# A change to a kernel

A Trainium2 kernel in raw Bass. Each change is traced through the code before it is run; then its result is given, and at the end why.

## The inputs

From the reference program:

~~~python
kernel_name = 'mk_conv_preact_d1_conv_nchw768_fd60a1'
_drawn_inputs = setup_inputs
def setup_inputs(seed: int = 0):
    np.random.seed(seed)
    _w = jnp.asarray
    def _rec_inputs():
        import jax
        import jax.numpy as jnp
        _gk = jax.random.key(seed)
        x = -0.0001538 + 1 * jax.random.normal(jax.random.fold_in(_gk, 1), (8, 768, 32, 32), jnp.float32)
        return x
    x = _rec_inputs()
    def _L0_conv_setup():
        import jax, jax.numpy as jnp
        import numpy as np
        N_HEADS = 12
        D_EMBED = 768
        D_HEAD = D_EMBED // N_HEADS
        key = jax.random.key(seed)
        k1, k2, k3, k4, k5 = jax.random.split(key, 5)
        b, c, h, w = (8, D_EMBED, 32, 32)
        scale = 1.0 / np.sqrt(D_EMBED)
        return {'x': jax.random.normal(k1, (b, c, h, w), dtype=jnp.float32), 'in_proj_w': jax.random.normal(k2, (3 * D_EMBED, D_EMBED), dtype=jnp.float32) * scale, 'in_proj_b': jax.random.normal(k3, (3 * D_EMBED,), dtype=jnp.float32) * 0.02, 'out_proj_w': jax.random.normal(k4, (D_EMBED, D_EMBED), dtype=jnp.float32) * scale, 'out_proj_b': jax.random.normal(k5, (D_EMBED,), dtype=jnp.float32) * 0.02}
    _L0_conv_all = _L0_conv_setup()
    _L0_conv_in = {k: v for k, v in _L0_conv_all.items() if k in ('in_proj_w', 'in_proj_b', 'out_proj_w', 'out_proj_b', )}
    del _L0_conv_all
    return {
        "x": x,
        "L0_conv_in_proj_w": _L0_conv_in["in_proj_w"],
        "L0_conv_in_proj_b": _L0_conv_in["in_proj_b"],
        "L0_conv_out_proj_w": _L0_conv_in["out_proj_w"],
        "L0_conv_out_proj_b": _L0_conv_in["out_proj_b"],
    }
def setup_inputs(seed=0):
    import zlib
    import numpy as np
    out = dict(_drawn_inputs(seed))
    spreads = {}
    factors = {'L0_conv_in_proj_b': 2.841, 'L0_conv_out_proj_b': 2.783}
    for name, (base, spread) in spreads.items():
        noise = np.random.default_rng([zlib.crc32(name.encode()), seed]).standard_normal(out[name].shape)
        drawn = base * np.exp(spread * noise) if base else spread * noise
        out[name] = jnp.asarray(drawn.astype(out[name].dtype))
    for name, factor in factors.items():
        out[name] = (out[name] * factor).astype(out[name].dtype)
    return out
~~~

## The kernel

This version passes the check below. Parts that the changes do not touch are left out, as marked.

~~~python
from contextlib import ExitStack
import concourse.bass as bass
from concourse import mybir
F32 = mybir.dt.float32
F32R = mybir.dt.float32r
ALU = mybir.AluOpType
ACT = mybir.ActivationFunctionType
AX_X = mybir.AxisListType.X
P = 128
HALF = 512
D = 64
GROUPS = 32
GN_EPS = 1e-5
SCALE = 0.125
def conv_attention_kernel(nc, x, w_all, b_qkv, b_out, group_mean, out):
    B, C, S = x.shape
    CT = C // P
    PAIRS = C // P
    KT = S // P
    NH = S // HALF
    STEPS = 2 * KT
    N = B * PAIRS
    HEADS = 2 * N
    TILES = N * STEPS
    UNIT = CT * P
    LAG = 2
    PARTS = PAIRS - 2
    PART = CT * NH // PARTS
    STAT_STEPS = (0, 1, 5)
# ... lines 30 to 44 stand in the diff
        return slice(i * HALF, (i + 1) * HALF)
    slots = {}
    chains = [("qk", 0, 0, 0), ("qk", 0, 0, 1), ("v", 0, 0, 0), ("v", 0, 0, 1), ("qk", 0, 1, 0)]
    for n in range(N):
        b, pair = divmod(n, PAIRS)
        outs = [("out", b - 1, *divmod(2 * pair + e, CT)) if b else None for e in range(2)]
        vs = [("v", n + 1, 0, i) if n + 1 < N else None for i in range(2)]
        mid, late = (outs, vs) if pair == PAIRS - 1 else (vs, outs)
        more = n + 1 < N
# ... lines 54 to 56 left out
    chains += [("out", B - 1, *divmod(c, CT)) for c in range(OUTS)]
    number = {c: k for k, c in enumerate(chains)}
    bank_of = {c: (0, 1, 0, 1, 1)[k] for k, c in enumerate(chains[0:5])}
    ends = {c: -1 for c in chains[0:5]}
    for n in range(N):
        for e, c in enumerate(slots[n]):
            if c:
                bank_of[c] = e % 2
                ends[c] = STEPS * n + 2 * e + 1
    nth = {}
    for kind in ("qk", "v", "out"):
        nth.update({c: k + 1 for k, c in enumerate([c for c in chains if c[0] == kind])})
# ... lines 69 to 71 left out
    for n in range(PAIRS - 1, N):
        b, pair = divmod(n, PAIRS)
        if pair < PAIRS - 1:
            w2_loads.append(out_chain(b - 1, 2 * pair + 1))
        elif n + 1 < N:
            w2_loads.append(("v", n + 1))
        if b and pair == PAIRS - 2:
            w2_loads.append(out_chain(b - 1, 2 * PAIRS - 1))
        elif n + 2 < N:
            w2_loads.append(("v", n + 2))
    def turn_step(n):
        return 14 if n % PAIRS == PAIRS - 1 else 6
# ... lines 84 to 90 left out
    def unit_of(s):
        n, g = divmod(s, STEPS)
        return unit_no.get(UNIT_STEPS[g](n)) if g in UNIT_STEPS and n < PAIRS else None
    def added(s):
        return s // KT * (KT - 1) + s % KT if s >= 0 else 0
    with ExitStack() as ctx:
        def sb(name, shape, dt=F32):
            return ctx.enter_context(nc.sbuf_tensor(name, shape, dt))
        def ps(name, shape):
            return ctx.enter_context(nc.psum_tensor(name, shape, F32))
        def sem(name):
            return ctx.enter_context(nc.semaphore(name))
        xs = sb("xs", [P, 3, S])
        xh = sb("xh", [P, CT, S], F32R)
        xl = sb("xl", [P, CT, S], F32R)
        wqk = [sb(f"wqk_{x}", [P, CT, P], F32R) for x in ("h", "l")]
        w1 = [sb(f"w1_{x}", [P, CT, P], F32R) for x in ("h", "l")]
        w2 = [sb(f"w2_{x}", [P, CT, P], F32R) for x in ("h", "l")]
        qa = sb("qa", [P, 2, S], F32R)
        ka = sb("ka", [P, 2, S], F32R)
        qb = sb("qb", [P, 2, S], F32R)
        kb = sb("kb", [P, 2, S], F32R)
        v = sb("v", [P, 2, KT, 2, P], F32R)
        work = sb("work", [P, CT, S])
        p_f = work[:, 0:2, :]
        v_t = work[:, 2, :]
        o_n = work[:, 3, :].rearrange("p (i s) -> p i s", i=NH)
        rcp = work[:, 4, :].rearrange("p (i s) -> p i s", i=NH)
        xr = work[:, 5, :].rearrange("p (i s) -> p i s", i=2)
        ph = sb("ph", [P, PH, S], F32R)
# ... lines 121 to 133 stand in the diff
        st = sb("st", [P, CT * NH, 6])
        mv = sb("mv", [P, 2])
        g_nmean = sb("g_nmean", [P, 1])
        g_diff = sb("g_diff", [P, 1])
        g_sq = sb("g_sq", [P, 1])
        g_var = sb("g_var", [P, 1])
        g_rstd = sb("g_rstd", [P, 1])
        minus_half = sb("minus_half", [P, 1])
        ps_s = ps("ps_s", [P, S])
        ps_m = ps("ps_m", [P, S])
# ... lines 144 to 149 stand in the diff
        w_lo_done = sem("w_lo_done")
        w_stored = {name: sem(f"w_stored_{name}") for name in ("qk", "v", "wo")}
        x0_in = [sem(f"x0_in{j}") for j in range(CT)]
        wqk_in = sem("wqk_in")
        w1_in = sem("w1_in")
        w2_in = sem("w2_in")
        xs_in = [sem(f"xs_in{i}") for i in range(3)]
        part_in = sem("part_in")
        xr_in = [sem(f"xr_in{i}") for i in range(2)]
        stored = [sem(f"stored{i}") for i in range(2)]
        o_spilled = sem("o_spilled")
        o_in = sem("o_in")
# ... lines 162 to 168 stand in the diff
        stats_done = sem("stats_done")
        gn_step = sem("gn_step")
        gn_rstd = sem("gn_rstd")
        mean_ready = sem("mean_ready")
        mean_read = sem("mean_read")
        x_cent = sem("x_cent")
        x_cent_odd = sem("x_cent_odd")
# ... lines 176 to 183 left out
        v_hi = sem("v_hi")
        v_lo = sem("v_lo")
        max_ready = sem("max_ready")
        max_done = sem("max_done")
        scores = sem("scores")
        p_exp = sem("p_exp")
        p_hi = sem("p_hi")
# ... lines 191 to 196 stand in the diff
        o_added = sem("o_added")
        o_norm = sem("o_norm")
        o_hi = sem("o_hi")
        o_lo = sem("o_lo")
        y_done = sem("y_done")
        block = ctx.enter_context(nc.Block())
        def wait(eng, s, value):
            if value > 0:
                eng.wait_ge(s, value)
# ... lines 206 to 218 left out
        def in_unit(t, x):
            return t.rearrange("p (j t d) -> p j t d", t=2, d=D)[:, :, x, :]
# ... lines 221 to 224 left out
        tail_o = [[ohs, ols], [t[:, 0:CT // 2, :].rearrange("p j s -> p (j s)").rearrange("p (k s) -> p k s", s=HALF)
# ... lines 226 to 229 left out
        tail_bank = [ps_c[0][:], ps_c[1][:], ps_m[:, 0:HALF], ps_m[:, HALF:], ps_s[:, 0:HALF], ps_s[:, HALF:]]
        spare = [xs[:, k // 2, half_of(k % 2)] for k in range(CT)] + [p_f[:, k // 2, half_of(k % 2)] for k in range(4)] + [
            xr[:, e, :] for e in range(2)]
        def turn_bank(n, i):
            return ps_o[:, half_of(i)] if n == 0 else ps_c[0][:]
# ... lines 235 to 237 left out
        def _(sp):
            def load_slot(b, j):
                sp.dma_start(xs[:, j % 3, :], x_dram[b, :, j, :]).then_inc(xs_in[j % 3], 16)
            def load_raw(u):
                name, n, h = units[u]
                first = {"qk": h, "v": 2, "wo": 3}[name] * UNIT
                sp.dma_start(raw_unit(u), w_all[n][:, first:first + UNIT]).then_inc(w_raw_in[u % 2], 16)
# ... lines 245 to 253 left out
                if u + 1 < len(units):
                    load_raw(u + 1)
            def load_unit(tiles, u, done):
                for t, d in zip(tiles, (w_hi_dram, w_lo_dram)):
                    sp.dma_start(t[:].bitcast(F32), d[u].rearrange("p (j n) -> p j n", j=CT)).then_inc(done, 16)
            def load_out_unit(tiles, j, done):
# ... lines 260 to 274 stand in the diff
                b, half, j = o[1:]
                wait(sp, stored[e], 16 * ((nth[o] - 1) // 2))
                sp.dma_start(xr[:, e, :], x_dram[b, :, j, half_of(half)]).then_inc(xr_in[e], 16)
            def spill(n, i):
                sp.wait_ge(o_hi, NH * n + i + 1)
                sp.wait_ge(o_lo, NH * n + i + 1)
# ... lines 281 to 283 left out
                for k, t in enumerate(tiles):
                    src = o_dram[b * PAIRS + pairs.start:b * PAIRS + pairs.stop, half, k]
                    sp.dma_start(t[:, pairs, :].bitcast(F32), src.rearrange("k p s -> p k s")).then_inc(done, 16)
            def store(e, o):
                b, half, j = o[1:]
                sp.wait_ge(y_done, nth[o])
# ... lines 290 to 296 stand in the diff
                sp.dma_start(ball[:, u:u + 1], b_qkv[u]).then_inc(consts_in, 16)
            sp.dma_start(bout[:], b_out).then_inc(consts_in, 16)
            store_unit(0)
            load_raw(2)
            store_unit(1)
            load_raw(3)
            store_unit(2)
            turn_max(0)
# ... lines 305 to 307 left out
            for n in range(N):
                b, pair = divmod(n, PAIRS)
                outs = [out_chain(b - 1, 2 * pair + e) for e in range(2)] if b else []
                tail = pair == PAIRS - 1
# ... lines 312 to 316 left out
                if PAIRS <= n + 1 < N:
# ... lines 318 to 324 left out
                if n == N - 1:
# ... lines 326 to 328 left out
                    for j in range(CT):
                        sp.dma_start(spare[j], x_dram[b, :, j, half_of(0)]).then_inc(tail_x_in[0], 16)
                if tail and n + 1 < N:
# ... lines 332 to 336 left out
                if tail and n + 1 < N:
# ... lines 338 to 343 left out
                if tail and n + 1 < N:
# ... lines 345 to 356 left out
                turn_max(2 * n + 1)
                if b and pair == 0:
# ... lines 359 to 364 left out
                if tail:
                    sp.wait_ge(o_spilled, 32 * NH * n)
                    load_o(b, 0, slice(0, PAIRS - 1), (ohs, ols), o_in)
                    if n == N - 1:
                        load_o(b, 1, slice(0, PAIRS - 1), tail_o[1], tail_o_in)
                if b + 1 < B and pair == PARTS:
                    sp.wait_ge(stats_done, CT + (b + 1) * PARTS)
# ... lines 372 to 374 left out
                if PAIRS <= n + 1 < N:
# ... lines 376 to 383 left out
                if b and pair == PAIRS - 2:
# ... lines 385 to 387 left out
                elif PAIRS <= n + 1 and n + 2 < N:
# ... lines 389 to 392 left out
                if n + 1 < N:
                    turn_max(2 * n + 2)
                if b and pair == PAIRS // 2 - 1:
                    sp.wait_ge(chain_done, number[outs[1]] + 1)
                    load_o(b - 1, 1, slice(0, PAIRS), (ohs, ols), o_in)
                if b + 1 < B and pair < PARTS:
                    sp.wait_ge(x_lo, (b + 1) * CT)
                    sp.wait_ge(stats_done, CT + b * PARTS + pair)
                    src = x_dram[b + 1].rearrange("p j s -> p (j s)")[:, pair * PART * HALF:(pair + 1) * PART * HALF]
                    sp.dma_start(xs[:].rearrange("p r s -> p (r s)")[:, 0:PART * HALF], src).then_inc(part_in, 16)
            spread_rcp(HEADS - 1)
            for e in range(2):
                sp.wait_ge(stored[e], 16 * (B - 1) * OUTS // 2)
            sp.wait_ge(p_lo, TILES)
            sp.wait_ge(p_sum, added(TILES - 1))
            for j in range(CT):
                sp.dma_start(spare[CT + j], x_dram[B - 1, :, j, half_of(1)]).then_inc(tail_x_in[1], 16)
            for c in range(OUTS):
                half, j = divmod(c, CT)
                o = out_chain(B - 1, c)
                sp.wait_ge(y_done, nth[o])
                sp.dma_start(out_dram[B - 1, :, j, half_of(half)], spare[c]).then_inc(stored[c % 2], 16)
            for e in range(2):
# ... lines 416 to 431 stand in the diff
            def duplicate(c):
                name, n, h, i = c
                k = 2 * (nth[c] - 1)
                pool.wait_ge(qk_hi, k + 2)
                nc.gpsimd.tensor_copy(qa[D:P, h, half_of(i)], qa[0:D, h, half_of(i)]).then_inc(qk_dup, 1)
# ... lines 437 to 450 stand in the diff
                n, g = divmod(s, STEPS)
                b, pair = divmod(n, PAIRS)
                if g % 2 == 0:
# ... lines 454 to 463 stand in the diff
                nc.gpsimd.tensor_tensor(pl[:, s % 2, :], p_f[:, s % 2, :], ph[:, s % PH, :].bitcast(F32), ALU.subtract).then_inc(p_lo, 1)
# ... lines 465 to 470 stand in the diff
        def _(act):
            def split_high(u):
                act.wait_ge(w_raw_in[u % 2], 16 * (u // 2 + 1))
                unit_free(act, u)
                high, raw = flat(unit_tiles(u)[0]), raw_unit(u)
                if units[u][0] == "qk":
                    nc.scalar.activation(in_unit(high, 0), in_unit(raw, 0), ACT.Copy, scale=SCALE)
# ... lines 478 to 480 left out
            def centre(b, j):
                act.wait_ge(mean_read, b + 1)
                if b:
                    act.wait_ge(xs_in[j % 3], 16 * (2 * (b - 1) + j // 3 + 1))
                nc.scalar.activation(x_slot(b, j), x_slot(b, j), ACT.Identity, bias=g_nmean[:]).then_inc(x_cent, 1)
            def normalise_hi(b, j):
                act.wait_ge(gn_rstd, b + 1)
# ... lines 488 to 494 left out
                nc.scalar.activation(xh[:, j, :], x_slot(b, j), ACT.Copy, scale=g_rstd[:]).then_inc(x_hi, 1)
            def read_chain(c):
                name, n, h, i = c
                if name == "qk":
                    act.wait_ge(chain_done, number[c] + 1)
                    bank = ps_c[bank_of[c]]
                    col = 3 * (n % PAIRS) + h
                    for rows, dst in ((slice(0, D), qa), (slice(D, P), ka)):
                        nc.scalar.activation(dst[rows, h, half_of(i)], bank[rows, :], ACT.Identity,
                                             bias=ball[rows, col:col + 1]).then_inc(qk_hi, 1)
                elif name == "v":
                    act.wait_ge(chain_done, number[c] + 1)
                    if i == 0:
                        wait(act, v_turned, NH * n)
                    bank = ps_c[bank_of[c]]
                    col = 3 * (n % PAIRS) + 2
                    nc.scalar.activation(v_t[:, half_of(i)], bank[:], ACT.Identity, bias=ball[:, col:col + 1]).then_inc(v_read, 1)
            def v_high(n, i):
                act.wait_ge(v_turned, NH * n + i + 1)
                wait(act, pv, STEPS * (n - 1))
                nc.scalar.activation(v[:, n % 2, i * KT // 2:(i + 1) * KT // 2, :, 0:D],
                                     turn_bank(n, i).rearrange("p (t h d) -> p t h d", h=2, d=D), ACT.Copy).then_inc(v_hi, 1)
            def o_high(n, i, high):
                act.wait_ge(o_norm, 2 * n + 2)
                if n < N - 1:
                    wait(act, o_spilled, 32 * (NH * n + i))
                nc.scalar.activation(high, o_n[:, i, :], ACT.Copy).then_inc(o_hi, 1)
            split_high(0)
            split_high(1)
            for j in range(0, CT, 2):
                centre(0, j)
# ... lines 526 to 532 stand in the diff
            for c in chains[2:4]:
                read_chain(c)
            for i in range(NH):
                v_high(0, i)
            split_high(3)
            for s in range(TILES + 2):
                n, g = divmod(s, STEPS)
                b, pair = divmod(n, PAIRS)
                hd, t = divmod(s, KT)
                for i in range(NH):
                    m, at = divmod(s - 1 - i, STEPS)
                    if m >= 0 and m + 1 < N and at == turn_step(m):
                        v_high(m + 1, i)
                if g % 2 == 0 and s < TILES:
# ... lines 547 to 549 left out
                if s < TILES:
                    act.wait_ge(scores, s + 1)
                    wait(act, p_lo, s - 1)
                    wait(act, p_sum, added(s - 1 if s % KT == 2 else s - 2))
                    nc.scalar.activation(p_f[:, s % 2, :], ps_s[:], ACT.Exp).then_inc(p_exp, 1)
                    act.wait_ge(p_exp, s + 1)
                    wait(act, pv, s - 2)
                    nc.scalar.activation(ph[:, s % PH, :], p_f[:, s % 2, :], ACT.Copy).then_inc(p_hi, 1)
                if hd and t == 1:
                    first = D * ((hd - 1) % 2)
                    act.wait_ge(pv, s - 1)
                    if first == 0:
                        wait(act, o_lo, NH * (hd // 2))
                    nc.scalar.activation(o_n[first:first + D, :, :].rearrange("p i s -> p (i s)"), ps_o[D - first:P - first, :],
                                         ACT.Copy).then_inc(bot, 1)
                if s < TILES and n and g in (5, 7):
                    o_high(n - 1, g // 7, oh[:])
                if s < TILES and b + 1 < B and pair == PAIRS - 1:
# ... lines 568 to 571 left out
                if s < TILES and unit_of(s) is not None:
                    split_high(unit_of(s))
            for i in range(NH):
                o_high(N - 1, i, tail_last[0][:, i, :])
        @block.vector
        def _(dve):
            def statistics(b, c, src):
                return nc.vector.bn_stats(st[:, c, :], src)
            def average(b):
                dve.wait_ge(stats_done, CT + b * PARTS)
                nc.vector.bn_aggr(mv[:], st[:]).then_inc(gn_step, 1)
            def read_mean(b):
                dve.wait_ge(mean_ready, 2 * b + 1)
                nc.vector.tensor_scalar(g_nmean[:], ps_m[:, 0:1], -1.0, None, ALU.mult).then_inc(mean_read, 1)
                dve.wait_ge(mean_read, b + 1)
                nc.vector.tensor_tensor(g_diff[:], mv[:, 0:1], g_nmean[:], ALU.add).then_inc(gn_step, 1)
                dve.wait_ge(gn_step, 4 * b + 2)
                nc.vector.scalar_tensor_tensor(g_sq[:], g_diff[:], g_diff[:], mv[:, 1:2], ALU.mult, ALU.add).then_inc(gn_step, 1)
            def read_var(b):
                dve.wait_ge(mean_ready, 2 * b + 2)
                nc.vector.tensor_scalar(g_var[:], ps_m[:, 0:1], GN_EPS, None, ALU.add).then_inc(gn_step, 1)
            def normalise_lo(b, j):
                dve.wait_ge(x_hi, b * CT + j + 1)
                nc.vector.scalar_tensor_tensor(xl[:, j, :], x_slot(b, j), g_rstd[:], xh[:, j, :].bitcast(F32),
                                               ALU.mult, ALU.subtract).then_inc(x_lo, 1)
            def read_chain(c):
                name, n, h, i = c
                bank = ps_c[bank_of[c]]
                if name == "qk":
                    col = 3 * (n % PAIRS) + h
                    dve.wait_ge(qk_hi, 2 * nth[c] - 1)
                    nc.vector.scalar_tensor_tensor(qb[0:D, h, half_of(i)], bank[0:D, :], ball[0:D, col:col + 1],
                                                   qa[0:D, h, half_of(i)].bitcast(F32), ALU.add, ALU.subtract)
                    dve.wait_ge(qk_hi, 2 * nth[c])
                    nc.vector.scalar_tensor_tensor(ka[0:D, h, half_of(i)], bank[D:P, :], ball[D:P, col:col + 1],
                                                   ka[D:P, h, half_of(i)].bitcast(F32), ALU.add, ALU.subtract).then_inc(qk_read, 1)
                elif name == "out":
# ... lines 609 to 611 left out
                    nc.vector.scalar_tensor_tensor(xr[:, e, :], bank[:], bout[:, j:j + 1], xr[:, e, :],
                                                   ALU.add, ALU.add).then_inc(y_done, 1)
            def v_low(n, i):
                dve.wait_ge(v_hi, NH * n + i + 1)
                part = v[:, n % 2, i * KT // 2:(i + 1) * KT // 2, :, :]
                nc.vector.tensor_tensor(part[:, :, :, D:P], turn_bank(n, i).rearrange("p (t h d) -> p t h d", h=2, d=D),
                                        part[:, :, :, 0:D].bitcast(F32), ALU.subtract).then_inc(v_lo, 1)
            def split_low(u):
                dve.wait_ge(w_hi_done, u + 1)
                (high, low), raw = [flat(t) for t in unit_tiles(u)], raw_unit(u)
                high = high.bitcast(F32)
                if units[u][0] == "qk":
                    nc.vector.scalar_tensor_tensor(in_unit(low, 0), in_unit(raw, 0), SCALE, in_unit(high, 0), ALU.mult, ALU.subtract)
                    nc.vector.tensor_tensor(in_unit(low, 1), in_unit(raw, 1), in_unit(high, 1), ALU.subtract).then_inc(w_lo_done, 1)
                else:
                    nc.vector.tensor_tensor(low, raw, high, ALU.subtract).then_inc(w_lo_done, 1)
# ... lines 628 to 633 stand in the diff
                    last = statistics(0, j * NH + k, x_slot(0, j)[:, half_of(k)])
                last.then_inc(stats_done, 1)
            average(0)
            read_mean(0)
            read_var(0)
            for j in range(1, CT, 2):
                nc.vector.tensor_scalar(x_slot(0, j), x_slot(0, j), g_nmean[:], None, ALU.add).then_inc(x_cent_odd, 1)
            split_low(0)
            for j in range(CT):
# ... lines 643 to 649 stand in the diff
                maximum(0, m, (ps_m, ps_s)[m % 2])
            for i in range(NH):
                v_low(0, i)
# ... lines 653 to 667 stand in the diff
                        v_low(m + 1, i)
                if last and 2 <= g < 2 + CT:
                    normalise_lo(b + 1, g - 2)
                if b + 1 < B and pair == PARTS and g == 8:
                    read_mean(b + 1)
                if b + 1 < B and pair == PARTS and g == 10:
                    read_var(b + 1)
                if g % 2 == 0 and s < TILES:
                    c = slots[n][g // 2 - 1] if g else slots[n - 1][7] if n else chains[4]
                    if c:
                        read_chain(c)
                maxes = MAXES.get(t, ()) if hd + 1 < HEADS else ()
                if maxes:
                    maximum(hd + 1, maxes[0], ps_m)
# ... lines 682 to 688 stand in the diff
                                            ALU.add).then_inc(p_sum, 1)
                if len(maxes) > 1:
                    maximum(hd + 1, maxes[1], ps_m)
                first = D * ((hd - 1) % 2)
                o_rows = o_n[first:first + D, :, :].rearrange("p i s -> p (i s)")
# ... lines 694 to 704 stand in the diff
                    k = STAT_STEPS.index(g)
                    if k == 0:
                        dve.wait_ge(part_in, (b * PARTS + pair) * 16)
                    done = statistics(b + 1, (pair - 1) * PART + k, xs[:].rearrange("p r s -> p (r s)")[:, half_of(k)])
                    if k == PART - 1:
                        done.then_inc(stats_done, 1)
                if s < TILES and b + 1 < B and pair == PARTS and g == 6:
                    average(b + 1)
            for c in range(OUTS):
                half, j = divmod(c, CT)
                o = out_chain(B - 1, c)
                dve.wait_ge(tail_x_in[half], 16 * CT)
                dve.wait_ge(chain_done, number[o] + 1)
                nc.vector.scalar_tensor_tensor(spare[c], tail_bank[j], bout[:, j:j + 1], spare[c],
# ... lines 719 to 726 stand in the diff
                                 start=True, stop=True).then_inc(mean_ready, 1)
            def chain_read(c):
                s, per = {"qk": (qk_read, 1), "v": (v_read, 1), "out": (y_done, 1)}[c[0]]
                pe.wait_ge(s, nth[c] * per)
            def bank_free(c):
                before = [a for a in chains[max(0, number[c] - 9):number[c]] if bank_of[a] == bank_of[c]]
                if before:
                    chain_read(before[-1])
            def run_chain(c, js):
                name, n, h, i = c
                bank = ps_c[bank_of[c]]
                if js.start == 0:
                    bank_free(c)
                if name in ("qk", "v"):
                    w = wqk if name == "qk" else w2
                    if i == 0 and js.start == 0:
# ... lines 743 to 748 left out
                    for j in js:
                        if name == "qk" and h == 0 and i == 0 and n % PAIRS == 0:
                            pe.wait_ge(x_lo, n // PAIRS * CT + j + 1)
                        for k, (ww, xx) in enumerate(((w[0], xh), (w[0], xl), (w[1], xh))):
                            last = nc.tensor.matmul(bank[:], ww[:, j, :], xx[:, j, half_of(i)], start=(j == 0 and k == 0),
                                                    stop=(j == CT - 1 and k == 2))
                else:
                    b, half, j_out = c[1:]
                    w = (w1, w2)[(nth[c] - 1) % 2]
                    if js.start == 0:
# ... lines 759 to 762 left out
                    for j in js:
# ... lines 764 to 769 left out
                        for k, (ww, oo) in enumerate(((w[0], ohs), (w[0], ols), (w[1], ohs))):
                            last = nc.tensor.matmul(bank[:], ww[:, j, :], oo[:, j, :], start=(j == 0 and k == 0),
                                                    stop=(j == CT - 1 and k == 2))
                if js.stop == CT:
                    last.then_inc(chain_done, 1)
            def max_tile(hd, m, bank):
                n, h = divmod(hd, 2)
                if m == 0:
# ... lines 778 to 788 stand in the diff
                for k in range(KT // 2):
                    at = i * HALF + k * P
                    last = nc.tensor.transpose(bank[:, k * P:(k + 1) * P], v_t[:, at:at + P], ident[:])
                last.then_inc(v_turned, 1)
            def values(u):
                n, h, t = u // STEPS, u // KT % 2, u % KT
                pe.wait_ge(p_hi, u + 1)
                if t == 0:
                    wait(pe, o_added, u // KT)
                    if h == 0:
                        pe.wait_ge(v_lo, NH * (n + 1))
                for i in range(NH):
                    nc.tensor.matmul(ps_o[:, half_of(i)], v[:, n % 2, t, h, :], ph[:, u % PH, half_of(i)], start=(t == 0), stop=False)
                pe.wait_ge(p_lo, u + 1)
                for i in range(NH):
                    last = nc.tensor.matmul(ps_o[:, half_of(i)], v[:, n % 2, t, h, :], pl[:, u % 2, half_of(i)], start=False,
                                            stop=(t == KT - 1))
                last.then_inc(pv, 1)
            def tail_part(c, ks):
                half, j = divmod(c, CT)
                w, (o_h, o_l) = tail_w[j], tail_o[half]
                for k in ks:
                    h, l = (o_h[:, k, :], o_l[:, k, :]) if k < PAIRS - 1 else [t[:, half, :] for t in tail_last]
                    for m, (ww, oo) in enumerate(((w[0], h), (w[0], l), (w[1], h))):
                        last = nc.tensor.matmul(tail_bank[j], ww[:, k, :], oo, start=(k == 0 and m == 0),
                                                stop=(k == PAIRS - 1 and m == 2))
                if ks.stop == PAIRS:
# ... lines 816 to 821 stand in the diff
                wait(pe, max_done, m - 1)
                max_tile(0, m, (ps_m, ps_s)[m % 2])
                if m == 1:
                    for i in range(NH):
# ... lines 826 to 831 stand in the diff
                hd, t = divmod(s, KT)
                h = hd % 2
                c = slots[n][g // 2] if s < TILES else None
                js = range(0, CT // 2) if g % 2 == 0 else range(CT // 2, CT)
                maxes = MAXES.get(t, ()) if hd + 1 < HEADS else ()
                if s < TILES:
                    wait(pe, p_exp, s)
                    if t == 0:
                        pe.wait_ge(max_in, 16 * (hd + 1))
                    rows = slice(t * P, (t + 1) * P)
                    for i in range(NH):
                        nc.tensor.matmul(ps_s[:, half_of(i)], ka[:, h, rows], qa[:, h, half_of(i)], start=True, stop=False)
                    for i in range(NH):
# ... lines 845 to 856 stand in the diff
                    if c:
                        run_chain(c, js)
                    if maxes:
                        next_max(hd + 1, maxes[0])
                    values(s - LAG)
                else:
                    if maxes:
                        next_max(hd + 1, maxes[0])
                    if s >= LAG:
                        values(s - LAG)
                    if c:
                        run_chain(c, js[0:1])
                    if len(maxes) > 1:
                        next_max(hd + 1, maxes[1])
# ... lines 871 to 888 stand in the diff
            pe.wait_ge(max_done, KT * HEADS)
            pe.wait_ge(p_exp, TILES)
            pe.wait_ge(tail_w_in, 16 * 12)
            pe.wait_ge(o_in, 96 * (B - 1) + 32)
            for c in range(CT):
                tail_part(c, range(0, PAIRS - 1))
            for c in range(CT):
                pe.wait_ge(o_lo, NH * (N - 1) + 1)
                tail_part(c, range(PAIRS - 1, PAIRS))
            pe.wait_ge(tail_o_in, 32)
            pe.wait_ge(o_lo, NH * N)
            for c in range(CT, OUTS):
                pe.wait_ge(y_done, nth[out_chain(B - 1, c - CT)])
                tail_part(c, range(0, PAIRS))
def kernel(x, L0_conv_in_proj_w, L0_conv_in_proj_b, L0_conv_out_proj_w, L0_conv_out_proj_b):
# ... lines 904 to 907 left out
    B, C, H, W = x.shape
    S, CT, PAIRS = H * W, C // P, C // P
    w_in = np.asarray(L0_conv_in_proj_w).reshape(3, PAIRS, 2, D, P, CT)
# ... lines 911 to 915 left out
    b_in = np.asarray(L0_conv_in_proj_b).reshape(3, PAIRS, 2, D)
    b_qk = b_in[0:2].transpose(1, 2, 0, 3).reshape(PAIRS, 2, P)
    b_v = b_in[2].reshape(PAIRS, 1, P)
    arrays = {
        "x_dram": np.ascontiguousarray(x.reshape(B, C, S)),
# ... lines 921 to 926 left out
    args = [nc.dram_tensor(n, a.shape, mybir.dt.from_np(a.dtype), kind="ExternalInput").ap() for n, a in arrays.items()]
    out = nc.dram_tensor("out_dram", (B, C, S), F32, kind="ExternalOutput").ap()
    conv_attention_kernel(nc, *args, out)
    r = run_bass_kernel_spmd(nc, [arrays], core_ids=[0])
    return r.results[0]["out_dram"].reshape(B, C, H, W)
~~~

## The check

Each version is built for the chip and then run in the instruction-level simulator with its race detector on. The run must end, and the outputs must be finite and agree with the reference within bounds. A version can fail by a data race, a semaphore race, a deadlock, NaN or inf, wrong values, a read of memory that it has not written, or a refusal by the build. The simulator fills memory that was never written with NaN and refuses most reads of bytes that still belong to an earlier tile.

## Change 1, to the kernel above

~~~diff
--- before.py
+++ after.py
@@ -30,15 +30,14 @@
     MAXES = {2: (0,), 3: (1, 2), 4: (3, 4), 5: (5, 6), 6: (7,)}
     OUTS = CT * NH
     PH = 3
-    CONSTS = 16 * (2 + 3 * PAIRS)
+    CONSTS = 16 * (1 + 3 * PAIRS)
     assert S == NH * HALF and NH == 2 and D * 2 == P and CT == 6 and PART == len(STAT_STEPS) and KT * P == S
     w_hi_dram = nc.dram_tensor("w_hi_scratch", [PAIRS * 3, P, UNIT], F32, kind="Internal").ap()
     w_lo_dram = nc.dram_tensor("w_lo_scratch", [PAIRS * 3, P, UNIT], F32, kind="Internal").ap()
     wo_hi_dram = nc.dram_tensor("wo_hi_scratch", [CT, P, PAIRS, P], F32, kind="Internal").ap()
     wo_lo_dram = nc.dram_tensor("wo_lo_scratch", [CT, P, PAIRS, P], F32, kind="Internal").ap()
     o_dram = nc.dram_tensor("o_scratch", [N, NH, 2, P, HALF], F32, kind="Internal").ap()
-    max_dram = nc.dram_tensor("max_scratch", [2, P, KT], F32, kind="Internal").ap()
-    inv_dram = nc.dram_tensor("inv_scratch", [2, P, KT], F32, kind="Internal").ap()
+    inv_dram = nc.dram_tensor("inv_scratch", [2, S], F32, kind="Internal").ap()
     x_dram = x.rearrange("b (p j) s -> b p j s", j=CT)
     out_dram = out.rearrange("b (p j) s -> b p j s", j=CT)
     def half_of(i):
@@ -121,13 +120,14 @@
         pl = sb("pl", [P, 2, S], F32R)
         sums = sb("sums", [P, S])
         nmx = sb("nmx", [P, 2, KT])
+        max_row = sb("max_row", [KT, P], F32R)
+        den = sb("den", [P, KT])
         dinv = sb("dinv", [P, 2, KT])
         oh = sb("oh", [P, HALF], F32R)
         ol = sb("ol", [P, HALF], F32R)
         ohs = sb("ohs", [P, PAIRS, HALF], F32R)
         ols = sb("ols", [P, PAIRS, HALF], F32R)
         ident = sb("ident", [P, P])
-        ones = sb("ones", [P, 1])
         ball = sb("ball", [P, 3 * PAIRS])
         bout = sb("bout", [P, CT])
         gmean = sb("gmean", [P, P])
@@ -144,6 +144,7 @@
         ps_o = ps("ps_o", [P, S])
         ps_c = [ps(f"ps_c{i}", [P, HALF]) for i in range(2)]
         consts_in = sem("consts_in")
+        gmean_in = sem("gmean_in")
         consts_set = sem("consts_set")
         w_raw_in = [sem(f"w_raw_in{i}") for i in range(2)]
         w_hi_done = sem("w_hi_done")
@@ -162,7 +163,8 @@
         tail_w_in = sem("tail_w_in")
         tail_o_in = sem("tail_o_in")
         tail_x_in = [sem(f"tail_x_in{i}") for i in range(2)]
-        max_out = sem("max_out")
+        max_turned = sem("max_turned")
+        max_copied = sem("max_copied")
         max_in = sem("max_in")
         inv_out = sem("inv_out")
         rcp_in = sem("rcp_in")
@@ -191,6 +193,7 @@
         p_lo = sem("p_lo")
         p_sum = sem("p_sum")
         pv = sem("pv")
+        den_turned = sem("den_turned")
         den_done = sem("den_done")
         den_inv = sem("den_inv")
         bot = sem("bot")
@@ -260,15 +263,13 @@
                 for t, d in zip(tiles, (wo_hi_dram, wo_lo_dram)):
                     sp.dma_start(t[:].bitcast(F32), d[j]).then_inc(done, 16)
             def turn_max(hd):
-                sp.wait_ge(max_done, KT * (hd + 1))
-                sp.dma_start(max_dram[hd % 2], nmx[:, hd % 2, :]).then_inc(max_out, 16)
-                sp.wait_ge(max_out, 16 * (hd + 1))
-                sp.dma_start(qb[D:D + 1, hd % 2, :].bitcast(F32), max_dram[hd % 2].rearrange("(o p) t -> o (p t)", o=1)).then_inc(max_in, 16)
+                sp.wait_ge(max_copied, hd + 1)
+                sp.dma_start(qb[D:D + 1, hd % 2, :].bitcast(F32).rearrange("o (t p) -> o t p", p=P), max_row[:].bitcast(F32)).then_inc(max_in, 16)
             def spread_rcp(hd):
                 sp.wait_ge(den_inv, hd + 1)
-                sp.dma_start(inv_dram[hd % 2], dinv[:, hd % 2, :]).then_inc(inv_out, 16)
+                sp.dma_start(inv_dram[hd % 2].rearrange("(t p) -> p t", p=P), dinv[:, hd % 2, :]).then_inc(inv_out, 16)
                 sp.wait_ge(inv_out, 16 * (hd + 1))
-                row = inv_dram[hd % 2].rearrange("(o p) t -> o (p t)", o=1).broadcast_to([D, S])
+                row = inv_dram[hd % 2:hd % 2 + 1, :].broadcast_to([D, S])
                 first = D * (hd % 2)
                 sp.dma_start(rcp[first:first + D, :, :].rearrange("p i s -> p (i s)"), row).then_inc(rcp_in, 16)
             def load_residual(e, o):
@@ -290,7 +291,7 @@
                 sp.dma_start(out_dram[b, :, j, half_of(half)], xr[:, e, :]).then_inc(stored[e], 16)
             for j in range(CT):
                 sp.dma_start(x_slot(0, j), x_dram[0, :, j, :]).then_inc(x0_in[j], 16)
-            sp.dma_start(gmean[:], group_mean).then_inc(consts_in, 16)
+            sp.dma_start(gmean[:], group_mean).then_inc(gmean_in, 16)
             load_raw(0)
             load_raw(1)
             for u in range(3 * PAIRS):
@@ -416,16 +417,20 @@
                 sp.wait_ge(stored[e], 16 * (B * OUTS // 2))
         @block.gpsimd
         def _(pool):
+            def rstd(b):
+                pool.wait_ge(gn_step, b * 4 + 4)
+                nc.gpsimd.tensor_tensor(g_rstd[:], g_var[:], minus_half[:], ALU.pow).then_inc(gn_rstd, 1)
             nc.gpsimd.memset(ident[:], 0.0).then_inc(consts_set, 1)
             pool.wait_ge(consts_set, 1)
             nc.gpsimd.affine_select(out=ident[:], in_=ident[:], compare_op=ALU.not_equal, fill=1.0, base=0,
                                     pattern=[[-1, P]], channel_multiplier=1).then_inc(consts_set, 1)
             pool.wait_ge(consts_set, 2)
             nc.gpsimd.memset(minus_half[:], -0.5).then_inc(consts_set, 1)
-            nc.gpsimd.memset(ones[:], 1.0).then_inc(consts_set, 1)
+            pool.wait_ge(consts_set, 3)
+            nc.gpsimd.memset(kb[D:D + 1, :, :].bitcast(F32), 1.0).then_inc(consts_set, 1)
             pool.wait_ge(consts_set, 4)
-            nc.gpsimd.memset(kb[D:D + 1, :, :].bitcast(F32), 1.0).then_inc(consts_set, 1)
-            pool.wait_ge(consts_set, 5)
+            rstd(0)
+            pool.wait_ge(gn_rstd, 1)
             pool.wait_ge(consts_in, CONSTS)
             q_bias = ball[0:D, :].rearrange("p (k u) -> p k u", u=3)[:, :, 0:2]
             nc.gpsimd.tensor_scalar(q_bias, q_bias, SCALE, None, ALU.mult).then_inc(consts_set, 1)
@@ -437,14 +442,15 @@
                 pool.wait_ge(qk_dup, k + 1)
                 nc.gpsimd.tensor_copy(kb[0:D, h, half_of(i)], ka[D:P, h, half_of(i)]).then_inc(qk_dup, 1)
                 pool.wait_ge(qk_dup, k + 2)
-            def rstd(b):
-                pool.wait_ge(gn_step, b * 4 + 4)
-                nc.gpsimd.tensor_tensor(g_rstd[:], g_var[:], minus_half[:], ALU.pow).then_inc(gn_rstd, 1)
+            def normalise(hd):
+                pool.wait_ge(rcp_in, 16 * hd)
+                pool.wait_ge(o_added, hd)
+                first = D * ((hd - 1) % 2)
+                rows = o_n[first:first + D, :, :].rearrange("p i s -> p (i s)")
+                nc.gpsimd.tensor_tensor(rows, rows, rcp[first:first + D, :, :].rearrange("p i s -> p (i s)"), ALU.mult).then_inc(o_norm, 1)
             def o_low(n, i, high, low):
                 pool.wait_ge(o_hi, NH * n + i + 1)
                 nc.gpsimd.tensor_tensor(low, o_n[:, i, :], high.bitcast(F32), ALU.subtract).then_inc(o_lo, 1)
-            rstd(0)
-            pool.wait_ge(gn_rstd, 1)
             for c in chains[0:2]:
                 duplicate(c)
             for s in range(TILES):
@@ -454,10 +460,13 @@
                     c = slots[n][g // 2 - 1] if g else slots[n - 1][7] if n else chains[4]
                     if c and c[0] == "qk":
                         wait(pool, p_lo, s)
+                        wait(pool, o_norm, s // KT - 1)
                         wait(pool, o_lo, NH * (n - 1) + (2 if g > 8 else 1 if g > 6 else 0))
                         duplicate(c)
                 if n and g in (6, 8):
                     o_low(n - 1, g // 8, oh[:], ol[:])
+                if s // KT and s % KT == 4:
+                    normalise(s // KT)
                 pool.wait_ge(p_hi, s + 1)
                 pool.wait_ge(p_sum, added(s))
                 wait(pool, pv, s - 1)
@@ -465,6 +474,7 @@
                 if b + 1 < B and pair == PARTS and g == 10:
                     rstd(b + 1)
                     pool.wait_ge(gn_rstd, b + 2)
+            normalise(HEADS)
             for i in range(NH):
                 o_low(N - 1, i, tail_last[0][:, i, :], tail_last[1][:, i, :])
         @block.scalar
@@ -526,7 +536,7 @@
             for j in range(CT):
                 normalise_hi(0, j)
             act.wait_ge(consts_in, CONSTS)
-            act.wait_ge(consts_set, 6)
+            act.wait_ge(consts_set, 5)
             for c in chains[0:2]:
                 read_chain(c)
             split_high(2)
@@ -628,6 +638,9 @@
             def maximum(hd, m, bank):
                 dve.wait_ge(max_ready, KT * hd + m + 1)
                 nc.vector.tensor_reduce(nmx[:, hd % 2, m:m + 1], bank[:], AX_X, ALU.max, negate=True).then_inc(max_done, 1)
+            def copy_maxima(hd):
+                dve.wait_ge(max_turned, hd + 1)
+                nc.vector.tensor_copy(max_row[:], ps_m[0:KT, 0:P]).then_inc(max_copied, 1)
             for j in range(CT):
                 dve.wait_ge(x0_in[j], 16)
                 for k in range(NH):
@@ -643,7 +656,7 @@
                 normalise_lo(0, j)
             split_low(1)
             dve.wait_ge(consts_in, CONSTS)
-            dve.wait_ge(consts_set, 6)
+            dve.wait_ge(consts_set, 5)
             for c in chains[0:2]:
                 read_chain(c)
             for m in range(2):
@@ -653,15 +666,20 @@
             split_low(2)
             for m in range(2, KT):
                 maximum(0, m, (ps_m, ps_s)[m % 2])
+            copy_maxima(0)
             split_low(3)
-            for s in range(TILES + 5):
+            for s in range(TILES + 2):
                 n, g = divmod(s, STEPS)
                 b, pair = divmod(n, PAIRS)
                 hd, t = divmod(s, KT)
                 last = n < N and b + 1 < B and pair == PAIRS - 1
                 if hd and t == 1:
+                    dve.wait_ge(den_turned, hd)
+                    nc.vector.tensor_reduce(den[:], ps_m[:].rearrange("p (t k) -> p t k", k=P), AX_X, ALU.add).then_inc(den_done, 1)
                     dve.wait_ge(den_done, hd)
-                    nc.vector.reciprocal(dinv[:, (hd - 1) % 2, :], ps_c[1][:, 0:KT]).then_inc(den_inv, 1)
+                    nc.vector.reciprocal(dinv[:, (hd - 1) % 2, :], den[:]).then_inc(den_inv, 1)
+                if t == 7 and hd + 1 < HEADS:
+                    copy_maxima(hd + 1)
                 for i in range(NH):
                     m, at = divmod(s - 1 - i, STEPS)
                     if m >= 0 and m + 1 < N and at == turn_step(m):
@@ -682,7 +700,7 @@
                 if s < TILES and t:
                     dve.wait_ge(p_exp, s + 1)
                     if t == 1:
-                        wait(dve, den_done, hd)
+                        wait(dve, den_turned, hd)
                     else:
                         dve.wait_ge(p_sum, added(s) - 1)
                     nc.vector.tensor_tensor(sums[:], p_f[:, (s - 1) % 2, :] if t == 1 else sums[:], p_f[:, s % 2, :],
@@ -694,11 +712,6 @@
                 if hd and t == 1:
                     dve.wait_ge(bot, hd)
                     nc.vector.tensor_tensor(o_rows, ps_o[first:first + D, :], o_rows, ALU.add).then_inc(o_added, 1)
-                if hd and t == 4:
-                    dve.wait_ge(rcp_in, 16 * hd)
-                    dve.wait_ge(o_added, hd)
-                    nc.vector.tensor_tensor(o_rows, o_rows, rcp[first:first + D, :, :].rearrange("p i s -> p (i s)"),
-                                            ALU.mult).then_inc(o_norm, 1)
                 if s < TILES and unit_of(s) is not None:
                     split_low(unit_of(s))
                 if s < TILES and b + 1 < B and 1 <= pair <= PARTS and g in STAT_STEPS:
@@ -719,8 +732,7 @@
                                                ALU.add, ALU.add).then_inc(y_done, 1)
         @block.tensor
         def _(pe):
-            pe.wait_ge(consts_set, 6)
-            pe.wait_ge(consts_in, CONSTS)
+            pe.wait_ge(gmean_in, 16)
             def mean(b, i):
                 pe.wait_ge(gn_step, 4 * b + 1 + 2 * i)
                 nc.tensor.matmul(ps_m[:, 0:1], gmean[:], mv[:, 0:1] if i == 0 else g_sq[:],
@@ -778,11 +790,16 @@
                     pe.wait_ge(qk_read, nth["qk", n, h, 1])
                     pe.wait_ge(qk_dup, 2 * nth["qk", n, h, 1])
                 for i in range(NH):
-                    last = nc.tensor.matmul(bank[:, half_of(i)], qa[:, h, m::KT], ka[:, h, half_of(i)], start=True, stop=True)
+                    last = nc.tensor.matmul(bank[:, half_of(i)], qa[:, h, m * P:(m + 1) * P], ka[:, h, half_of(i)], start=True, stop=True)
                 last.then_inc(max_ready, 1)
             def next_max(hd, m):
+                if m == 0:
+                    wait(pe, den_inv, hd - 1)
                 pe.wait_ge(max_done, KT * hd + m)
                 max_tile(hd, m, ps_m)
+            def turn_max(hd):
+                pe.wait_ge(max_done, KT * (hd + 1))
+                nc.tensor.transpose(ps_m[0:KT, 0:P], nmx[:, hd % 2, :], ident[:]).then_inc(max_turned, 1)
             def turn_v(n, i):
                 pe.wait_ge(v_read, nth["v", n, 0, NH - 1])
                 bank = turn_bank(n, i)
@@ -816,6 +833,7 @@
                     last.then_inc(chain_done, 1)
             mean(0, 0)
             mean(0, 1)
+            pe.wait_ge(consts_set, 5)
             for c in chains[0:4]:
                 run_chain(c, range(0, CT))
             for m in range(KT):
@@ -826,6 +844,7 @@
                         turn_v(0, i)
                 if m == 3:
                     run_chain(chains[4], range(0, CT))
+            turn_max(0)
             for s in range(TILES + 2):
                 n, g = divmod(s, STEPS)
                 b, pair = divmod(n, PAIRS)
@@ -845,12 +864,9 @@
                         last = nc.tensor.matmul(ps_s[:, half_of(i)], kb[0:D + 1, h, rows], qb[0:D + 1, h, half_of(i)],
                                                 start=False, stop=True)
                     last.then_inc(scores, 1)
-                if c and js.start == 0:
-                    if bank_of[c] == 1:
-                        wait(pe, den_inv, hd)
-                    else:
-                        turned = len([m for m in range(N - 1) for i in range(NH) if STEPS * m + turn_step(m) + i < s]) + NH
-                        pe.wait_ge(v_lo, turned)
+                if c and js.start == 0 and bank_of[c] == 0:
+                    turned = len([m for m in range(N - 1) for i in range(NH) if STEPS * m + turn_step(m) + i < s]) + NH
+                    pe.wait_ge(v_lo, turned)
                 if t == 2:
                     if b + 1 < B and pair == PARTS and g == 10:
                         pe.wait_ge(gn_step, 4 * b + 8)
@@ -871,18 +887,21 @@
                     if c:
                         run_chain(c, js[1:])
                 if hd and t == 0:
-                    chain_read([a for a in ends if bank_of[a] == 1 and ends[a] < s][-1])
-                    wait(pe, den_inv, hd - 1)
                     pe.wait_ge(p_sum, (KT - 1) * hd)
-                    for m in range(KT):
-                        last = nc.tensor.matmul(ps_c[1][:, m:m + 1], sums[:, m::KT], ones[:], start=True, stop=True)
-                    last.then_inc(den_done, 1)
+                    wait(pe, max_copied, min(hd + 1, HEADS))
+                    if s < TILES and b + 1 < B and pair == PARTS and g == 8:
+                        pe.wait_ge(mean_read, b + 2)
+                    for k in range(KT):
+                        last = nc.tensor.transpose(ps_m[:, k * P:(k + 1) * P], sums[:, k * P:(k + 1) * P], ident[:])
+                    last.then_inc(den_turned, 1)
+                if t == 6 and hd + 1 < HEADS:
+                    turn_max(hd + 1)
                 if s < TILES and n + 1 < N and g - turn_step(n) in range(NH):
                     if g > turn_step(n):
                         pe.wait_ge(v_lo, NH * (n + 1) + 1)
                     turn_v(n + 1, g - turn_step(n))
                 if s < TILES and b + 1 < B and pair == PARTS and g in (7, 9):
-                    pe.wait_ge(max_done, KT * (2 * n + 2))
+                    pe.wait_ge(*((max_copied, 2 * n + 2) if g == 7 else (den_inv, 2 * n + 1)))
                     mean(b + 1, g // 9)
             chain_read(out_chain(B - 2, OUTS - 1))
             pe.wait_ge(den_inv, HEADS)
~~~

### Trace

1. The hunks in order.
- `CONSTS` drops by 16. `max_dram` goes. `inv_dram` becomes `[2, S]`.
- `max_row [8,128]` F32R and `den [128,8]` are added, `ones` goes.
- Semaphores `gmean_in`, `max_turned`, `max_copied`, `den_turned` are added; `max_out` goes.
- SP `turn_max` copies `max_row` to row 64 of `qb`. `spread_rcp` changes its DRAM layout.
- Pool: `rstd(0)` moves earlier, `consts_set` ends at 5, and `normalise` is taken over from DVE.
- DVE: `copy_maxima` and a `den` reduction are added; the loop ends at TILES+2.
- PE: contiguous `qa` slices, `turn_max` into `ps_m`, 8 transposes of `sums` into `ps_m` in place of matmuls into `ps_c[1]`, new waits at the means.

2. Constants. Increments on `consts_in` are 18 for `ball` and 1 for `bout`: 19 = 1+3·6. `gmean` has its own semaphore, and PE waits for 16. `consts_set` counts ident memset 1, select 2, `minus_half` 3, `kb` row 4, `q_bias` 5. ACT, DVE and PE wait for 5. Pool passes `consts_in` before 5, so 5 also covers the constants. Could `rstd(0)` in front of `q_bias` deadlock? It needs `gn_step` 4, from DVE and from PE's two means; PE needs only `gmean_in` there. No cycle.

3. Space, per partition:
- `xs` 12288, `xh`+`xl` 49152, six weight tiles 18432: 79872.
- `qa`..`kb` 32768, `v` 16384, `work` 24576: 153600.
- `ph` 12288, `pl` 8192, `sums` 4096: 178176.
- `oh`+`ol` 4096, `ohs`+`ols` 24576, `ident` and `gmean` 1024: 207872.
- The small ones (`nmx`, `dinv`, `ball`, `bout`, `st`, `mv`, scalars) are about 550, then `max_row` 512 and `den` 32: about 208970.
The Trainium skill's SBUF page leaves about 208 KiB = 212992 usable. It fits, with about 4000 bytes over.

4. Index layout. Tile m takes `qa[:, h, m * P:(m + 1) * P]`, so `nmx[p, m]` belongs to query 128m+p. Its transpose is `ps_m[m, p]`, copied to `max_row[m, p]`, then to `qb` column 128m+p through "o (t p) -> o t p". Consistent. `sums[key, 128k+q]` transposed gives `ps_m[q, 128k+key]`; the reduction over the inner 128 gives `den[q, k]`. The DRAM view "(t p) -> p t" puts it at 128k+q, and the row is broadcast in order. Consistent. The transposes take fp32 input and fp32 identity, and each output of 128 columns stays in one bank.

5. Operands. The max DMA has destination [1,8,128] and source [8,128], equal in count and differing in rank. Whether the builder objects is not shown. The SBUF source steps partitions only in dim 0, as the skill's SBUF page asks; the destination has one partition. The element-strided store to `inv_dram` is slow, not wrong. Rounding the maximum to F32R alters the shift of numerator and denominator alike, so it cancels. Pool's `normalise` touches only SBUF, both inputs on the same partitions.

6. `ps_m` at startup. `turn_max(0)` waits `max_done` 8, so the last tiles are read. `copy_maxima(0)` waits `max_turned` 1. The next writer is `next_max(1, 0)` at s=2, which waits `max_done` 8 and nothing on `max_copied`. Does it overwrite before the copy? At s=0 PE waited `max_in` 16, and that DMA was issued after `max_copied` 1. Closed.

7. `ps_m` in the middle, hd=2, s=16 to 23.
- t=0: PE waits `p_sum` 14 and `max_copied` 3; `copy_maxima(2)`, at s=15, is the third. The transposes raise `den_turned` to 2.
- t=1: DVE waits 2, reduces, waits `den_done` 2, and the reciprocal gives `den_inv` 2.
- t=2: `next_max(3, 0)` waits `den_inv` 2. Right.
- t=6: after tile 7, `turn_max(3)` waits `max_done` 32. DVE's maximum at its own t=6 step gives it. What can stop DVE before that? `read_chain` needs a chain finished at PE's previous step; `p_sum` and `copy_maxima` come later. No cycle shows.
- t=7: `copy_maxima(3)` finds `max_turned` 4.
Last: s=TILES waits `max_copied` HEADS, which is 96 by s=TILES-9+8, and DVE's range includes TILES+1 for the final reduction. PE's tail waits `den_inv` HEADS before `ps_m` is reused.

8. The mean column in `ps_m`. For pair 4, g=7, PE waits `max_copied` 2n+2, which is `copy_maxima(2n+1)`. At g=8 the transposes wait `mean_read` b+2, raised by `read_mean(b + 1)` in DVE's g=8. At g=9, `den_inv` 2n+1 is raised at DVE's g=9 before anything PE still owes. At g=10 PE waits `gn_step` 4b+8, after `read_var`. Every overlap is closed.

9. `sums` and `ps_c[1]`. DVE at t=1 waits `den_turned` hd before it rewrites `sums`. With `ps_c[1]` no longer holding denominators, the removed `den_inv` wait protects nothing; `bank_free` still takes the previous chain's read, and the `v_lo` wait for bank 0 stays.

10. `max_row` and `qb`. Could `copy_maxima(1)` at s=7 overwrite under the first DMA? PE waited `max_in` 16 before scores 0, ACT follows, and DVE has waited `p_exp`. Closed; each later head repeats it, and that also keeps successive `max_in` DMAs apart. The `qb` row of head hd was last read by scores of head hd-2, long before PE's `turn_max(hd)`.

11. Moved normalisation. `normalise(hd)` reads and writes `o_n` rows of head hd-1 after `o_added` hd, and `rcp` after `rcp_in` 16·hd. ACT's `o_high(n-1)` waits `o_norm` 2n, given at Pool's g=4 before ACT's g=5. `o_low` follows through `o_hi`. ACT's next write to rows 0:64 waits `o_lo`; that same wait precedes the later write to rows 64:128.

12. The reader of `rcp` changed engine while `spread_rcp` waits only `den_inv`. Is the reuse ordered? `spread_rcp(3)` overwrites what `normalise(2)` read at s=20; it follows `den_inv` 4 at s=33. Pool's `p_lo` 21 follows `normalise(2)` on every core's own stream, and PE waits `p_lo` through 31 in `values` before its transposes at s=32. Those give `den_turned`, then DVE's `den_inv`, then SP. The skill's GPSIMD page says cores drift, but full completion of the `p_lo` instruction requires every core's earlier share. The same chain covers `inv_dram`, `dinv` and successive `rcp_in` counts.

13. Pool's cross-core reads. `duplicate` works on `qa`, `ka`, `kb`, disjoint from `o_n` and `rcp`; it still waits `p_lo`. `normalise` reads rows on the same partitions that DVE wrote. At the end `normalise(HEADS)` waits `rcp_in` 16·HEADS from `spread_rcp(HEADS - 1)`, which is before SP's tail waits on anything from it. No deadlock. Some SP lines around the other `spread_rcp` calls are left out; the dependence on them moves from DVE t=4 to Pool t=4, and PE needs that Pool step only at t=6.

14. Weighing: no printed line gives a certain fault. The riskiest access is the reuse of `rcp` with its reader on Pool, closed by `pe.wait_ge(p_lo, u + 1)` ahead of the `den_turned` transposes. The remaining doubt is the rank mismatch of the `max_row` DMA and the left-out SP order. The forecast is a pass.

Verdict before the run: it passes the check (chance of passing: 80 in 100).

### Result

The version was refused by the build.

~~~text
ValueError: Your last dimension for inv_scratch ap.ap=[[1, 128], [128, 8]] isn't contiguous! This results in O(n) DMAs for 1 element each. Fix or silence with `dma_start(..., allow_slow_non_contiguous=True)` or `with nc.allow_non_contiguous_dma(reason=...)`, which add [1, 1] padding
  line 948, in kernel: conv_attention_kernel(nc, *args, out)
  line 240, in conv_attention_kernel: @block.sync
  line 375, in _: spread_rcp(2 * n)
  line 270, in spread_rcp: sp.dma_start(inv_dram[hd % 2].rearrange("(t p) -> p t", p=P), dinv[:, hd % 2, :]).then_inc(inv_out, 16)
~~~

## Trying a fix

The message names the store in `spread_rcp`: the view "(t p) -> p t" of `inv_scratch` has [[1, 128], [128, 8]], so its last dimension steps 128 elements and each of the 8 reciprocals of a partition needs its own descriptor. The change brought this view in because the transposes of contiguous slices of `sums` leave query 128k+q in `den[q, k]`. This repair makes each partition's 8 values adjacent in query order. If transpose k takes `sums[:, k::KT]`, `den[q, k]` and `dinv` belong to query 8q+k. A "(p t) -> p t" store then has steps 8 and 1, and the broadcast row stays in order. Reordering on the load would only move the stride there. The maximum's copy has contiguous last dimensions on both sides and needs no edit.

~~~diff
--- before.py
+++ after.py
@@ -268,5 +268,5 @@
             def spread_rcp(hd):
                 sp.wait_ge(den_inv, hd + 1)
-                sp.dma_start(inv_dram[hd % 2].rearrange("(t p) -> p t", p=P), dinv[:, hd % 2, :]).then_inc(inv_out, 16)
+                sp.dma_start(inv_dram[hd % 2].rearrange("(p t) -> p t", t=KT), dinv[:, hd % 2, :]).then_inc(inv_out, 16)
                 sp.wait_ge(inv_out, 16 * (hd + 1))
                 row = inv_dram[hd % 2:hd % 2 + 1, :].broadcast_to([D, S])
@@ -893,5 +893,5 @@
                         pe.wait_ge(mean_read, b + 2)
                     for k in range(KT):
-                        last = nc.tensor.transpose(ps_m[:, k * P:(k + 1) * P], sums[:, k * P:(k + 1) * P], ident[:])
+                        last = nc.tensor.transpose(ps_m[:, k * P:(k + 1) * P], sums[:, k::KT], ident[:])
                     last.then_inc(den_turned, 1)
                 if t == 6 and hd + 1 < HEADS:
~~~

The store's last dimension now has step 1, and the new index 8q+k agrees in the transposes, the store and the row. `sums[:, k::KT]` has 128 columns; the passing kernel already read `sums` with that stride as a matmul operand. No count, semaphore or space changes. The build had already got past `turn_max(0)`, so the rank mismatch of the maximum's DMA was accepted there. The remaining risk is a fault in the other engines' blocks or a race that this refusal hid. Chance of passing: 80 in 100.

The patched version failed with a data race.

~~~text
RaceCondition: Serialization hazard (Pool instruction with Q7 core 4 reading SBUF partitions 64-79 then Pool instruction with Q7 core 0 reading SBUF partitions 64-79): the earlier instruction is Pool instruction #48 and engine Pool is only synchronized with Pool instructions through #46 when the current instruction issues; two Q7 cores both reading, or both writing, the same 16 SBUF partitions at the same time can corrupt data and hang the Pool engine (seen on trn2 hardware). Make the Pool engine wait for the earlier instruction's completion before it issues the current one.
Earlier instruction:
I-2478 :  PL TensorTensor wait:S[pv]>=18 out=[dt.float32r@pl_set+1024:[[2048, 128], [1, 1024]]] in=[dt.float32@work_set+1024:[[6144, 128], [1, 1024]], dt.float32@ph_set+1024:[[3072, 128], [1, 1024]]] op=AluOpType.subtract  update:S[p_lo]++1
Current instruction:
[cut]
~~~

### A second try, on top of the first

The build now accepts the store, so the first fault is gone and a race that it hid shows. The earlier instruction, #48 with `pv`>=18, is the `p_lo` subtraction of step s=19, on 128 partitions, where core 4 serves 64-79. The text of the current one is cut. At s=20 the change puts `normalise(2)` on Pool, with `first` 64, so core 0 serves 64-79. It waits for `rcp_in` and `o_added`, while Pool is synchronized only through #46. A repair must wait for `p_lo` and the earlier `o_lo` before each `normalise`. The mirror slip follows it: step 20's subtraction returns 64-79 to core 4 with no wait on `o_norm`. Waits inside `normalise` cover both directions and the call after the loop: `p_lo` is 8·hd+4 there, or TILES at the end.

~~~diff
--- before.py
+++ after.py
@@ -444,4 +444,6 @@
                 pool.wait_ge(qk_dup, k + 2)
             def normalise(hd):
+                pool.wait_ge(p_lo, min(KT * hd + 4, TILES))
+                wait(pool, o_lo, NH * (hd // 2 - 1))
                 pool.wait_ge(rcp_in, 16 * hd)
                 pool.wait_ge(o_added, hd)
@@ -449,4 +451,5 @@
                 rows = o_n[first:first + D, :, :].rearrange("p i s -> p (i s)")
                 nc.gpsimd.tensor_tensor(rows, rows, rcp[first:first + D, :, :].rearrange("p i s -> p (i s)"), ALU.mult).then_inc(o_norm, 1)
+                pool.wait_ge(o_norm, hd)
             def o_low(n, i, high, low):
                 pool.wait_ge(o_hi, NH * n + i + 1)
~~~

All the added waits count Pool instructions already issued. Before `normalise(hd)` at t=4 Pool has issued 8·hd+4 subtractions, TILES at the end, and at least NH·(hd//2-1) `o_low`. The wait on `o_norm` hd follows its own increment. So no cycle can arise, and the cores' work on 64-127 is separated on both sides. `duplicate` already has its waits. A race in a later step, such as around the means of the next batch in `ps_m`, remains possible. Chance of passing: 80 in 100.

The patched version passed the check.

The pass confirms both patches together: the contiguous store, and Pool's ordering around `normalise`; it was not run on a chip. They cure the faults but over-order. "before each `normalise`" is too wide: with odd `hd`, `first` is 0 and the cores match the full-width work. Such calls need no added wait, so some core overlap is given up. The sentence that a repair must also wait for the earlier `o_lo` asks too much: each counted `o_low` is issued before a subtraction that the `p_lo` wait counts, so the `p_lo` wait covers it on every core. Contiguous `sums` slices also go. Waiting only where `first` is 64 is another place to mend; no run tested it.

## Why change 1 failed

The rule comes from the build: in raw Bass, as here, a DMA whose last dimension is strided is refused unless the call or a context permits it. The Trainium skill's DMA page agrees that a strided last dimension lowers to one descriptor per element. The passing kernel was protected by its `[2, P, KT]` scratch, whose rows are contiguous, and got its query order from strided slices on PE.

The refusal hid a second fault. In a Pool compute instruction the Q7 cores are counted from the operand's start partition, so an instruction on 64 to 127 and one on all 128 partitions put different cores on the same 16 partitions. Program order does not hold the later one back, as the skill's GPSIMD page says, so where both read, or both write, those partitions, Pool needs a wait for the earlier one's completion, or an explicit drain, before it issues the later one. Before the change DVE did this multiplication, and the question did not arise.

On a chip. The build refuses this version, so no program exists and nothing reaches a chip.

The trace in hindsight. Step 5 went wrong: "The element-strided store to `inv_dram` is slow, not wrong." It saw the stride and assumed that the build tolerates slowness, though the printed store carries no permission. Step 4 had approved the same view for its index order alone. Step 14 put its doubt on the `max_row` DMA, whose two sides differ in rank; that line is unchanged in the patched version, so the build accepts it. Its sentence "no printed line gives a certain fault" is false: the printed store in `spread_rcp` is the line that the build refused.

Steps 12 and 13 missed the second fault. Step 12 followed the cores' drift only for the reuse of `rcp`. Step 13 checked that `normalise` uses "the same partitions that DVE wrote", and did not compare its start partition with that of the Pool instructions on either side, the `p_lo` subtractions, which start at 0.

To carry over. When a change alters the layout of a DRAM scratch tensor or adds a `rearrange` to a DMA, write out the step and count pairs of both sides and confirm that the last dimension steps by 1, or that the call or a context around it gives the builder's permission. A view that is right in index order can still be refused.
